# A change to a kernel

A Trainium2 kernel in raw Bass. Each change is traced through the code before it is run; then its result is given, and at the end why.

## The inputs

From the reference program:

~~~python
kernel_name = 'mk_xattn_ffn_d1_seqx_r4_77f853'
~~~

The reference program's inputs, by name, type and shape:

~~~text
x: float32 [8, 256, 256]
ctx_1024: float32 [8, 256, 256]
mask_BxS2_ik1: int32 [8, 256]
L0_ffn_w1_w: float32 [1024, 256]
L0_ffn_w1_s: float32 [1024]
L0_ffn_w2_w: float32 [1024, 256]
L0_ffn_w2_s: float32 [1024]
L0_ffn_h1_w: float32 [1024, 1024]
L0_ffn_h1_s: float32 [1024]
L0_ffn_h2_w: float32 [1024, 1024]
L0_ffn_h2_s: float32 [1024]
L0_ffn_w3_w: float32 [256, 1024]
L0_ffn_w3_s: float32 [256]
~~~

## The kernel

This version passes the check below. Parts that the changes do not touch are left out, as marked.

~~~python
from contextlib import ExitStack
import concourse.bass as bass
from concourse import mybir
F32 = mybir.dt.float32
F32R = mybir.dt.float32r
BF16 = mybir.dt.bfloat16
I32 = mybir.dt.int32
U16 = mybir.dt.uint16
ALU = mybir.AluOpType
ACT = mybir.ActivationFunctionType
AXIS = mybir.AxisListType
P = 128
BATCH, SEQ, EMB, HID = 8, 256, 256, 1024
PAIR = 2
TOK = PAIR * SEQ
TILES = BATCH // PAIR
ROWS = TOK // P
EC = EMB // P
HC = HID // P
KEYS = P + SEQ
EPS = 1e-5
SCALE = float(EMB) ** -0.5
MASKED = -5.0e35
FLOOR = -1.0e35
PIECE = 1024
GU_P = 2 * EC * HID // PIECE
H_P = HC * HID // PIECE
DOWN_P = HC * EMB // PIECE
PIECES = GU_P + 2 * H_P + DOWN_P
HID1_CHUNKS = ((0, 3), (3, 5), (5, 8))
HID2_CHUNKS = ((0, 3), (3, 5), (5, 8))
GATE_UP_A, GATE_UP_B, GATE_UP_C, HID1A, HID1B, HID1C, HID2A, HID2B, LAST = range(9)
FLAG_ENDS = (1, 2, 4, 7, 9, 12, 15, 17, PIECES)
FLAG_PIECES = tuple(zip((0, *FLAG_ENDS), FLAG_ENDS))
RING = 6
CH = 3 * HC
FIRST_ROWS = (1, 0, 3, 2)
def xattn_ffn(nc, x, ctx_rows_d, ctx_cols_d, mask_d, weights_d, scales_d, down_scale_d, out):
    staged_d = nc.dram_tensor("weights_staged", [PIECES, P, PIECE], F32).ap()
    x_v = x.rearrange("(t r p) d -> t p r d", p=P, r=ROWS)
    ctx_v = ctx_rows_d.rearrange("(t r p) d -> t p r d", p=P, r=ROWS)
    out_v = out.rearrange("(t r p) d -> t p r d", p=P, r=ROWS)
    stack = ExitStack()
    with stack:
        def sb(name, shape, dt=F32):
            return stack.enter_context(nc.sbuf_tensor(name, shape, dt))
        def sem(name):
            return stack.enter_context(nc.semaphore(name))
# ... lines 49 to 53 left out
        x_in = sb("x_in", [P, ROWS, EMB])
        x_attn = sb("x_attn", [P, ROWS, EMB])
        residual = sb("residual", [P, ROWS, EMB])
        ctx_rows = sb("ctx_rows", [P, ROWS, EMB])
        ctx_cols = sb("ctx_cols", [P, EC, TOK])
        mask = sb("mask", [P, PAIR, KEYS])
        work = sb("work", [P, ROWS * EMB])
        turned = sb("turned", [P, EC * TOK])
# ... lines 62 to 65 left out
        ident = sb("ident", [P, P])
        tri = sb("tri", [P, PAIR, P])
# ... lines 68 to 73 left out
        mean_var = sb("mean_var", [P, ROWS, 2])
        var_eps = sb("var_eps", [P, ROWS])
        rstd = sb("rstd", [P, ROWS])
        minus_half = sb("minus_half", [P, ROWS])
        row_max = sb("row_max", [P, ROWS])
        neg_max = sb("neg_max", [P, ROWS])
        row_sum = sb("row_sum", [P, ROWS])
# ... lines 81 to 83 left out
        xn = work[:].rearrange("p (r d) -> p r d", r=ROWS)
        probs = work[:, 0:PAIR * KEYS].rearrange("p (b k) -> p b k", b=PAIR)
        q_cols = turned[:].rearrange("p (b c t) -> p b c t", b=PAIR, c=EC)
        test_out = scaled[:].rearrange("p n d -> p (n d)").bitcast(BF16)
        xn_first = act32[:, 0:2].rearrange("p n (r d) -> p (n r) d", d=EMB)
        first_pieces = [h_hi[1][:, 2 * n:2 * n + 2].rearrange("p c t -> p (c t)") for n in range(2)]
        raw_pieces = [gate[:].rearrange("p n t -> p (n t)"), residual[:].rearrange("p r d -> p (r d)")]
        probs_t = turned[:, 0:PAIR * KEYS].rearrange("p (b k) -> p b k", b=PAIR)
        gate_scale, up_scale, h1_scale, h2_scale = (scales[:, n] for n in range(4))
        att = [stack.enter_context(nc.psum_tensor(f"att{n}", [P, 512], F32)) for n in range(2)]
        ring = [stack.enter_context(nc.psum_tensor(f"ring{n}", [P, 512], F32)) for n in range(RING)]
        first_bank = [ring[0], ring[1], att[0], att[1]]
        staged = [sem(f"staged{n}") for n in range(PIECES)]
        loaded = [sem(f"loaded{n}") for n in range(PIECES)]
        scales_in = sem("scales_in")
        down_scale_in = sem("down_scale_in")
        x_loaded = [sem(f"x_loaded{b}") for b in range(PAIR)]
        ctx_cols_in = sem("ctx_cols_in")
        ctx_rows_in = sem("ctx_rows_in")
        mask_loaded = sem("mask_loaded")
        out_stored = sem("out_stored")
        ident_made = sem("ident_made")
        idle_made = sem("idle_made")
        tri_made = sem("tri_made")
        pool_step = sem("pool_step")
        rstd_ready = sem("rstd_ready")
        ones_made = sem("ones_made")
# ... lines 111 to 121 left out
        moments = sem("moments")
        xn_ready = sem("xn_ready")
        maxed = sem("maxed")
        mask_step = sem("mask_step")
        mask_made = sem("mask_made")
        neg_ready = sem("neg_ready")
        inv_ready = sem("inv_ready")
# ... lines 129 to 141 left out
        gate_mm = sem("gate_mm")
        raw_in = [sem(f"raw_in{n}") for n in range(2)]
        first_copied = sem("first_copied")
        first_stats = sem("first_stats")
        first_moments = sem("first_moments")
        first_rstd = sem("first_rstd")
        first_dev = [sem(f"first_dev{r}") for r in range(ROWS)]
        first_turned = sem("first_turned")
        first_q = [sem(f"first_q{r}") for r in range(ROWS)]
        first_scores = [sem(f"first_scores{r}") for r in range(ROWS)]
        first_maxed = sem("first_maxed")
# ... lines 153 to 171 left out
        def probs_cols(r):
            return slice(0, P) if r % 2 == 0 else slice(P, KEYS)
        def key_cols(q):
            return slice(0, P) if q == 0 else slice(P, KEYS)
        block = stack.enter_context(nc.Block())
        @block.sync
        def _(sp):
            def load_queries(t):
                for b in range(PAIR):
                    rows = slice(2 * b, 2 * b + 2)
                    sp.dma_start(x_in[:, rows], x_v[t][:, rows]).then_inc(x_loaded[b], 16)
            def load_keys(t):
                sp.dma_start(ctx_cols[:], ctx_cols_d[t]).then_inc(ctx_cols_in, 16)
            def load_mask(t):
                sp.dma_start(mask[:, :, P:KEYS].bitcast(I32), mask_d[t].partition_broadcast(P)).then_inc(mask_loaded, 16)
            def load_values(t):
                sp.dma_start(ctx_rows[:], ctx_v[t]).then_inc(ctx_rows_in, 16)
            def load_next(t):
                sp.wait_ge(x_attn_done, ROWS * t)
                load_queries(t)
                load_keys(t)
                load_mask(t)
                load_values(t)
            def stage(n):
                sp.dma_start(staged_d[n], weights_d[n]).then_inc(staged[n], 16)
# ... lines 197 to 203 left out
            def load_raw(n):
                sp.dma_start(raw_pieces[n], weights_d[n]).then_inc(raw_in[n], 16)
            load_queries(0)
            load_mask(0)
            load_keys(0)
            load_raw(0)
            load_values(0)
            load_raw(1)
            stage(2)
# ... lines 213 to 239 left out
        def _(pool):
            steps = [0]
            def chain(ins):
                ins.then_inc(pool_step, 1)
                steps[0] += 1
                pool.wait_ge(pool_step, steps[0])
            chain(nc.gpsimd.memset(ident[:], 0.0))
            nc.gpsimd.affine_select(out=ident[:], in_=ident[:], compare_op=ALU.not_equal, fill=1.0, base=0,
                                    pattern=[[-1, P]], channel_multiplier=1).then_inc(ident_made, 1)
            chain(nc.gpsimd.memset(minus_half[:], -0.5))
            chain(nc.gpsimd.memset(tri[:], 0.0))
            chain(nc.gpsimd.affine_select(out=tri[:], in_=tri[:], compare_op=ALU.is_ge, fill=MASKED, base=0,
                                          pattern=[[0, PAIR], [-1, P]], channel_multiplier=1))
            nc.gpsimd.memset(ones[:], 1.0).then_inc(ones_made, 1)
            def make_mask(t):
                pool.wait_ge(mask_loaded, 16 * (t + 1))
                chain(nc.gpsimd.tensor_scalar(mask[:, :, P:KEYS], mask[:, :, P:KEYS].bitcast(I32), 0.0, MASKED,
                                              ALU.is_equal, ALU.mult))
                nc.gpsimd.tensor_tensor(mask[:, :, 2 * P:KEYS], mask[:, :, 2 * P:KEYS], tri[:], op=ALU.add
                                        ).then_inc(mask_made, 1)
                nc.gpsimd.tensor_tensor(mask[:, :, 0:P], mask[:, :, P:2 * P], tri[:], op=ALU.add
                                        ).then_inc(mask_made, 1)
            def rstd_of(cols):
                chain(nc.gpsimd.tensor_scalar(var_eps[:, cols], mean_var[:, cols, 1], 1.0, EPS, ALU.mult, ALU.add))
                return nc.gpsimd.tensor_tensor(rstd[:, cols], var_eps[:, cols], minus_half[:, cols], op=ALU.pow)
            def make_rstd(t, norm):
                pool.wait_ge(moments, ROWS * (2 * (t - 1) + norm + 1))
                rstd_of(slice(0, ROWS)).then_inc(rstd_ready, 1)
            def first_rstd_of(rows, count):
                pool.wait_ge(first_moments, count)
                rstd_of(slice(min(rows), max(rows) + 1)).then_inc(first_rstd, len(rows))
            def first_weights(n):
                pool.wait_ge(raw_in[n], 16)
                nc.gpsimd.tensor_copy(first_pieces[n], raw_pieces[n]).then_inc(first_copied, 1)
            make_mask(0)
            first_rstd_of((0, 1), 2)
            first_rstd_of((2, 3), 4)
            first_weights(0)
            first_rstd_of((1,), 5)
            first_rstd_of((0,), 6)
            first_weights(1)
            first_rstd_of((2, 3), 8)
# ... lines 282 to 286 left out
        def _(act):
            def test_piece(n, piece=None, landed=None):
                act.wait_ge(landed or loaded[n], 16)
                if n:
                    act.wait_ge(low_summed, n)
                low = (weights[:, n] if piece is None else piece).bitcast(U16)[:, 0:2 * PIECE:2]
                nc.scalar.activation(test_out, low, ACT.Copy, accum_out=low_sums[:, n:n + 1]
                                     ).then_inc(low_summed, 1)
# ... lines 295 to 299 left out
            def first_deviation(r, count):
                act.wait_ge(first_moments, count)
                nc.scalar.activation(xn[:, r], x_in[:, r], ACT.Identity, bias=mean_var[:, r, 0:1], scale=-1.0
                                     ).then_inc(first_dev[r], 1)
            def first_queries(r):
                act.wait_ge(first_turned, FIRST_ROWS.index(r) + 1)
                b, q = divmod(r, 2)
                nc.scalar.activation(q_cols[:, b, :, q * P:(q + 1) * P],
                                     first_bank[r][:, 0:EMB].rearrange("p (c t) -> p c t", c=EC), ACT.Copy,
                                     scale=-SCALE).then_inc(first_q[r], 1)
            def first_exponentials(r):
                act.wait_ge(first_neg[r], 1)
                cols = probs[:, r // 2, probs_cols(r)]
                nc.scalar.activation(cols, cols, ACT.Exp, bias=neg_max[:, r:r + 1], scale=rstd[:, r:r + 1],
                                     accum_out=row_sum[:, r:r + 1]).then_inc(first_probs[r], 1)
            def first_evacuate_probs(r):
                act.wait_ge(first_probs_turned[r], 1)
                cols = probs_cols(r)
                nc.scalar.activation(probs_t[:, r // 2, cols], first_bank[r][:, cols], ACT.Copy
                                     ).then_inc(first_probs_t[r], 1)
            def first_split(r):
                act.wait_ge(first_xn_turned[r], 1)
                nc.scalar.activation(xn_hi[:, :, r * P:(r + 1) * P],
                                     first_bank[r][:, 0:EMB].rearrange("p (c t) -> p c t", c=EC), ACT.Copy
                                     ).then_inc(first_xn_hi[r], 1)
# ... lines 325 to 366 left out
            def tile(t, tests=None, more=True):
                tests = tests or {}
                first_layer(t, tests.get("first layer", []))
                for layer in range(2):
                    for c in range(HC):
                        gelu(t, layer, c)
                        if (layer, c) == (0, 1):
                            set_residual(t)
                        for n in tests.get((layer, c), []):
                            test_piece(n)
                        if more and (layer, c) == (0, HID1_CHUNKS[1][1] - 1):
                            evacuate_q(t + 1)
                        if more and (layer, c) == (0, HC - 1):
                            exponentials(t + 1)
                if more:
                    split_xn(t + 1)
                    load_table(1, ACT.Silu)
            def load_table(n, function):
                nc.scalar.activation(table_out[:, n:n + 1], zero_col[:], function)
            act.wait_ge(down_free, ROWS)
            load_table(0, ACT.Exp)
            first_deviation(1, 1)
            first_queries(1)
            first_queries(0)
            first_deviation(3, 3)
            first_deviation(2, 4)
            first_exponentials(1)
            first_exponentials(0)
            first_evacuate_probs(0)
            test_piece(0, raw_pieces[0], raw_in[0])
            first_exponentials(3)
            first_evacuate_probs(3)
            test_piece(1, raw_pieces[1], raw_in[1])
            first_exponentials(2)
            first_split(1)
            first_evacuate_probs(2)
            first_split(0)
            load_table(1, ACT.Silu)
            first_split(3)
            first_split(2)
            for n in range(*FLAG_PIECES[GATE_UP_C]):
                test_piece(n)
            act.wait_ge(scales_in, 16)
            tests = {"first layer": list(range(*FLAG_PIECES[HID1A]))}
            after = ((0, 0), (0, 0), (0, 1), (0, 1), (0, 2), (0, 3), (0, 4), (0, 5), (0, 6), (0, 7),
# ... lines 412 to 419 left out
        def _(dve):
            def norm_stats(r, src):
                nc.vector.bn_stats(out=stats[:, r], in_=src[:, r]).then_inc(stats_step, 1)
            def wait_stats(t, norm, r):
                dve.wait_ge(stats_step, ROWS * (2 * (t - 1) + norm) + r + 1)
            def norm_moments(r):
                nc.vector.bn_aggr(out=mean_var[:, r], in_=stats[:, r]).then_inc(moments, 1)
# ... lines 427 to 432 left out
                nc.vector.tensor_scalar(xn[:, r], src[:, r], mean_var[:, r, 0:1], factor,
                                        ALU.subtract, ALU.mult).then_inc(xn_ready, 1)
            def wait_scores(t):
                dve.wait_ge(mask_made, 2 * (t + 1))
                dve.wait_ge(rstd_ready, 2 * t - 1)
                dve.wait_ge(scores_done, PAIR * t)
            def mask_and_max(t, b):
# ... lines 440 to 472 left out
            def lo_part(t, n, buf, c):
                nc.vector.tensor_tensor(h_lo[buf][:, c], act32[:, n % 3], h_hi[buf][:, c].bitcast(F32),
                                        op=ALU.subtract).then_inc(split, 1)
            def first_moments_of(r, src, count):
                nc.vector.bn_stats(out=stats[:, r], in_=src[:, r]).then_inc(first_stats, 1)
                dve.wait_ge(first_stats, count)
                nc.vector.bn_aggr(out=mean_var[:, r], in_=stats[:, r]).then_inc(first_moments, 1)
            def first_deviation(r, count):
                dve.wait_ge(first_moments, count)
                nc.vector.tensor_scalar(xn[:, r], x_in[:, r], mean_var[:, r, 0:1], -1.0, ALU.subtract, ALU.mult
                                        ).then_inc(first_dev[r], 1)
            def first_queries(r):
                dve.wait_ge(first_turned, FIRST_ROWS.index(r) + 1)
                b, q = divmod(r, 2)
                nc.vector.tensor_scalar(q_cols[:, b, :, q * P:(q + 1) * P],
                                        first_bank[r][:, 0:EMB].rearrange("p (c t) -> p c t", c=EC), -SCALE, None,
                                        ALU.mult).then_inc(first_q[r], 1)
            def first_max(r):
                dve.wait_ge(first_scores[r], 1)
                nc.vector.tensor_tensor_reduce(out=probs[:, r // 2, probs_cols(r)],
                                               in0=first_bank[r][:, 0:(r % 2 + 1) * P],
                                               in1=mask[:, r // 2, probs_cols(r)], scale=1.0, scalar=FLOOR,
                                               op0=ALU.add, op1=ALU.max, accum_out=row_max[:, r:r + 1]
                                               ).then_inc(first_maxed, 1)
                dve.wait_ge(first_maxed, FIRST_ROWS.index(r) + 1)
                nc.vector.scalar_tensor_tensor(out=neg_max[:, r:r + 1], in0=row_max[:, r:r + 1], scalar=-1.0,
                                               in1=rstd[:, r:r + 1], op0=ALU.mult, op1=ALU.mult
                                               ).then_inc(first_neg[r], 1)
            def first_evacuate_probs(r):
                dve.wait_ge(first_probs_turned[r], 1)
                cols = probs_cols(r)
                nc.vector.tensor_copy(probs_t[:, r // 2, cols], first_bank[r][:, cols]).then_inc(first_probs_t[r], 1)
            def first_inverse(rows, count):
                for r in rows:
                    dve.wait_ge(first_probs[r], 1)
                cols = slice(min(rows), max(rows) + 1)
                nc.vector.reciprocal(inv_sum[:, cols], row_sum[:, cols]).then_inc(first_inv, 1)
                dve.wait_ge(first_inv, count)
            def first_attention(r, count):
                dve.wait_ge(first_attended[r], 1)
                nc.vector.scalar_tensor_tensor(out=x_attn[:, r], in0=first_bank[r][:, 0:EMB], scalar=inv_sum[:, r:r + 1],
                                               in1=x_in[:, r], op0=ALU.mult, op1=ALU.add).then_inc(x_attn_done, 1)
                dve.wait_ge(x_attn_done, FIRST_ROWS.index(r) + 1)
                first_moments_of(r, x_attn, count)
            def first_normalise(r, count):
                dve.wait_ge(first_rstd, count)
                nc.vector.tensor_scalar(xn_first[:, r], x_attn[:, r], mean_var[:, r, 0:1], rstd[:, r:r + 1],
                                        ALU.subtract, ALU.mult).then_inc(first_xn[r], 1)
            def first_split(r):
                dve.wait_ge(first_xn_hi[r], 1)
                toks = slice(r * P, (r + 1) * P)
                nc.vector.tensor_tensor(xn_lo[:, :, toks], first_bank[r][:, 0:EMB].rearrange("p (c t) -> p c t", c=EC),
                                        xn_hi[:, :, toks].bitcast(F32), op=ALU.subtract).then_inc(xn_split, 1)
            def take_flag(flag):
                dve.wait_ge(flag_mm, flag + 1)
                nc.vector.tensor_reduce(seg_flags[0:1, flag:flag + 1], flag_bank(flag)[0:1], axis=AXIS.X, op=ALU.add
                                        ).then_inc(flag_ready, 1)
# ... lines 530 to 610 left out
            nc.vector.memset(zero_col[:], 0.0).then_inc(down_free, ROWS)
            nc.vector.memset(h_lo[0][:, 0].bitcast(F32), 0.0).then_inc(idle_made, 1)
            dve.wait_ge(x_loaded[0], 16)
            first_moments_of(1, x_in, 1)
            first_moments_of(0, x_in, 2)
            first_deviation(0, 2)
            dve.wait_ge(x_loaded[1], 16)
            first_moments_of(3, x_in, 3)
            first_moments_of(2, x_in, 4)
            dve.wait_ge(mask_made, 2)
            dve.wait_ge(first_rstd, 2)
            first_max(1)
            first_max(0)
            first_queries(3)
            first_queries(2)
            first_evacuate_probs(1)
            dve.wait_ge(first_rstd, 4)
            first_max(3)
            first_inverse((0, 1), 1)
            first_attention(1, 5)
            first_attention(0, 6)
            first_max(2)
            first_normalise(1, 5)
            first_split(1)
            first_normalise(0, 6)
            first_inverse((2, 3), 2)
            first_split(0)
            take_flag(GATE_UP_A)
            first_attention(3, 7)
            first_attention(2, 8)
            take_flag(GATE_UP_B)
            for r in (3, 2):
                first_normalise(r, 8)
            for r in (3, 2):
                first_split(r)
            dve.wait_ge(scales_in, 16)
# ... lines 647 to 651 left out
        def _(pe):
# ... lines 653 to 658 left out
                            ins = nc.tensor.transpose(att[b][:, at:at + P], xn[:, r, c * P:(c + 1) * P], ident[:])
                    ins.then_inc(done, 1)
            def scores(t):
                pe.wait_ge(ctx_cols_in, 16 * (t + 1))
                for b in range(PAIR):
                    pe.wait_ge(q_evacuated, PAIR * (t - 1) + b + 1)
                    for q in range(2):
                        cols = key_cols(q)
                        for c in range(EC):
                            ins = nc.tensor.matmul(att[b][:, cols], q_cols[:, b, c, q * P:(q + 1) * P],
                                                   ctx_cols[:, c, b * SEQ:b * SEQ + (q + 1) * P],
                                                   start=(c == 0), stop=(c == EC - 1))
                    ins.then_inc(scores_done, 1)
            def turn_probs(t, b):
                pe.wait_ge(probs_ready, ROWS * (t - 1) + 2 * b + 2)
                for n in range(KEYS // P):
                    ins = nc.tensor.transpose(att[b][:, n * P:(n + 1) * P], probs[:, b, n * P:(n + 1) * P],
                                              ident[:])
                ins.then_inc(probs_turned, 1)
# ... lines 678 to 716 left out
            def hidden(t, layer, chunks, dt):
                src = layer % 2
                for c in chunks:
                    if c == 0 and layer == 0:
                        pe.wait_ge(gated, HC * t + HC - 2)
                    elif c == 0:
                        pe.wait_ge(gelu_done, 2 * HC * t + HC - RING + 1)
                    elif c >= RING:
                        pe.wait_ge(gelu_done, 2 * HC * t + HC * layer + c - RING + 1)
                    bank = ring[(2 * HC + HC * layer + c) % RING]
                    for k in range(HC):
                        if c == 0:
                            pe.wait_ge(split, CH * t + HC * layer + k + 1)
                        w = weights[:, GU_P + H_P * layer + c, k * P:(k + 1) * P].bitcast(dt)
                        for part in (h_hi[src], h_lo[src]):
                            ins = nc.tensor.matmul(bank[:], w, part[:, k].bitcast(dt),
                                                   start=(k == 0 and part is h_hi[src]),
                                                   stop=(k == HC - 1 and part is h_lo[src]))
                    ins.then_inc(hid_mm, 1)
# ... lines 736 to 753 left out
            def segment(flag, products):
                pe.wait_ge(flag_ready, flag + 1)
                if flag in (GATE_UP_A, GATE_UP_B):
                    pe.wait_ge(first_copied, flag + 1)
                value = pe.value_load(seg_flags[0:1, flag:flag + 1].bitcast(I32), min_val=0, max_val=2**31 - 1)
                with pe.If(value == 0):
                    products(F32R)
                with pe.Else():
                    products(F32)
            def sum_flag(flag):
                first, end = FLAG_PIECES[flag]
                pe.wait_ge(low_summed, end)
                nc.tensor.matmul(flag_bank(flag), ones[:], low_sums[:, first:end], start=True, stop=True
                                 ).then_inc(flag_mm, 1)
            def first_tile():
                gate_up = lambda flag, chunks, b=None: segment(flag, lambda dt: gate_and_up(0, chunks, dt, b))
                hid1 = lambda flag, *chunks: segment(flag, lambda dt: hidden(0, 0, chunks, dt))
                hid2 = lambda flag, *chunks: segment(flag, lambda dt: hidden(0, 1, chunks, dt))
                gate_up(GATE_UP_A, (0, 1), 0)
                sum_flag(GATE_UP_B)
                gate_up(GATE_UP_B, (2,), 0)
                first_turn_xn(3)
                first_turn_xn(2)
                gate_up(GATE_UP_A, (0, 1), 1)
                gate_up(GATE_UP_B, (2,), 1)
                gate_up(GATE_UP_B, (3,))
                sum_flag(GATE_UP_C)
                gate_up(GATE_UP_C, (4, 5))
                sum_flag(HID1A)
                gate_up(GATE_UP_C, (6, 7))
# ... lines 784 to 838 left out
            def stay_busy(n):
                for _ in range(n):
                    nc.tensor.matmul(ring[RING - 1][:], h_lo[0][:, 0, 0:P], h_lo[0][:, 0], start=True, stop=True)
            def first_turn(r):
                pe.wait_ge(first_dev[r], 1)
                for c in range(EC):
                    ins = nc.tensor.transpose(first_bank[r][:, c * P:(c + 1) * P], xn[:, r, c * P:(c + 1) * P], ident[:])
                ins.then_inc(first_turned, 1)
            def first_score(r):
                b, q = divmod(r, 2)
                pe.wait_ge(first_q[r], 1)
                for c in range(EC):
                    ins = nc.tensor.matmul(first_bank[r][:, 0:(q + 1) * P], q_cols[:, b, c, q * P:(q + 1) * P],
                                           ctx_cols[:, c, b * SEQ:b * SEQ + (q + 1) * P],
                                           start=(c == 0), stop=(c == EC - 1))
                ins.then_inc(first_scores[r], 1)
            def first_turn_probs(r):
                cols = probs_cols(r)
                pe.wait_ge(first_probs[r], 1)
                for at in range(cols.start, cols.stop, P):
                    ins = nc.tensor.transpose(first_bank[r][:, at:at + P], probs[:, r // 2, at:at + P], ident[:])
                ins.then_inc(first_probs_turned[r], 1)
            def first_attend(r):
                b, q = divmod(r, 2)
                cols = probs_cols(r)
                pe.wait_ge(first_probs_t[r], 1)
                for k in range(q + 1):
                    at = cols.start + k * P
                    ins = nc.tensor.matmul(first_bank[r][:, 0:EMB], probs_t[:, b, at:at + P], ctx_rows[:, 2 * b + k],
                                           start=(k == 0), stop=(k == q))
                ins.then_inc(first_attended[r], 1)
            def first_turn_xn(r):
                pe.wait_ge(first_xn[r], 1)
                for c in range(EC):
                    ins = nc.tensor.transpose(first_bank[r][:, c * P:(c + 1) * P], xn_first[:, r, c * P:(c + 1) * P],
                                              ident[:])
                ins.then_inc(first_xn_turned[r], 1)
            pe.wait_ge(idle_made, 1)
            stay_busy(7)
            pe.wait_ge(ident_made, 1)
            first_turn(1)
            first_turn(0)
            pe.wait_ge(ctx_cols_in, 16)
            first_score(1)
            first_score(0)
            first_turn(3)
            first_turn(2)
            stay_busy(2)
            first_turn_probs(1)
            first_score(3)
            first_turn_probs(0)
            pe.wait_ge(ctx_rows_in, 16)
            first_attend(1)
            first_score(2)
            first_attend(0)
            first_turn_probs(3)
            stay_busy(2)
            first_attend(3)
            stay_busy(4)
            first_turn_xn(1)
            first_turn_probs(2)
            stay_busy(2)
            first_turn_xn(0)
            first_attend(2)
            pe.wait_ge(ones_made, 1)
            sum_flag(GATE_UP_A)
            first_tile()
            for t in range(1, TILES - 1):
                tile(t)
            tile(TILES - 1, more=False)
def kernel(**inputs):
# ... lines 910 to 912 left out
    def chunked(w, chunks):
        w = np.asarray(w)
        return w.reshape(chunks, -1, w.shape[1] // P, P).transpose(0, 3, 2, 1)
    x = np.asarray(inputs["x"]).reshape(BATCH * SEQ, EMB)
    ctx = np.asarray(inputs["ctx_1024"])
    key_mask = np.asarray(inputs["mask_BxS2_ik1"])
    gate_up = np.stack([chunked(inputs["L0_ffn_w1_w"], HC), chunked(inputs["L0_ffn_w2_w"], HC)], axis=2)
    gate_up = gate_up.reshape(GU_P, 2, P, PIECE // 2).transpose(0, 2, 1, 3).reshape(GU_P, P, PIECE)
    hidden = [chunked(inputs[f"L0_ffn_h{n}_w"], HC).reshape(H_P, P, PIECE) for n in (1, 2)]
    down = chunked(inputs["L0_ffn_w3_w"], 1).reshape(P, DOWN_P, PIECE).transpose(1, 0, 2)
    scales = np.stack([np.asarray(inputs[f"L0_ffn_{n}_s"]).reshape(HC, P).T for n in ("w1", "w2", "h1", "h2")], axis=1)
    arrays = {
        "in_x": x,
        "in_ctx_rows": ctx.reshape(BATCH * SEQ, EMB),
        "in_ctx_cols": ctx.reshape(TILES, TOK, EC, P).transpose(0, 3, 2, 1),
        "in_mask": key_mask.reshape(TILES, PAIR, SEQ),
        "in_weights": np.concatenate([gate_up, *hidden, down]),
        "in_scales": scales,
# ... lines 931 to 934 left out
    args = [nc.dram_tensor(k, a.shape, mybir.dt.from_np(a.dtype), kind="ExternalInput").ap() for k, a in arrays.items()]
    out = nc.dram_tensor("out_dram", (BATCH * SEQ, EMB), F32, kind="ExternalOutput").ap()
# ... lines 937 to 940 left out
~~~

## The check

Each version is built for the chip and then run in the instruction-level simulator with its race detector on. The run must end, and the outputs must be finite and agree with the reference within bounds. A version can fail by a data race, a semaphore race, a deadlock, NaN or inf, wrong values, a read of memory that it has not written, or a refusal by the build. The simulator fills memory that was never written with NaN and refuses most reads of bytes that still belong to an earlier tile. The race detector takes semaphore waits and drains, with what follows from them, as order. Queue order serves between TensorE's matmuls and transposes, except in the row-tile case below; on another engine it does not order a compute instruction's write after an earlier compute instruction's read, whatever the distance. It also counts as data races, when nothing orders them, two engines on one PSUM bank and 32-partition quadrant, reads included; two matmuls from different row tiles of one tiling mode into one bank and quadrant; and two Pool instructions in which different Q7 cores both read or both write the same 16 partitions, the cores being counted from each operand's start partition. A wait on an engine's compute instruction covers its earlier compute instructions. Most reads of SBUF or PSUM bytes last written under another tensor's name are refused, padding included.

## Change 1, to the kernel above

~~~diff
--- before.py
+++ after.py
@@ -20,7 +20,7 @@
 KEYS = P + SEQ
 EPS = 1e-5
 SCALE = float(EMB) ** -0.5
-MASKED = -5.0e35
+MASKED = -2.0 ** 118
 FLOOR = -1.0e35
 PIECE = 1024
 GU_P = 2 * EC * HID // PIECE
@@ -37,8 +37,6 @@
 FIRST_ROWS = (1, 0, 3, 2)
 def xattn_ffn(nc, x, ctx_rows_d, ctx_cols_d, mask_d, weights_d, scales_d, down_scale_d, out):
     staged_d = nc.dram_tensor("weights_staged", [PIECES, P, PIECE], F32).ap()
-    x_v = x.rearrange("(t r p) d -> t p r d", p=P, r=ROWS)
-    ctx_v = ctx_rows_d.rearrange("(t r p) d -> t p r d", p=P, r=ROWS)
     out_v = out.rearrange("(t r p) d -> t p r d", p=P, r=ROWS)
     stack = ExitStack()
     with stack:
@@ -55,7 +53,7 @@
         x_attn = sb("x_attn", [P, ROWS, EMB])
         residual = sb("residual", [P, ROWS, EMB])
         ctx_rows = sb("ctx_rows", [P, ROWS, EMB])
-        ctx_cols = sb("ctx_cols", [P, EC, TOK])
+        ctx_cols = sb("ctx_cols", [P, PAIR, EC, SEQ])
         mask = sb("mask", [P, PAIR, KEYS])
         work = sb("work", [P, ROWS * EMB])
         turned = sb("turned", [P, EC * TOK])
@@ -74,6 +72,7 @@
         mean_var = sb("mean_var", [P, ROWS, 2])
         var_eps = sb("var_eps", [P, ROWS])
         rstd = sb("rstd", [P, ROWS])
+        neg_rstd = sb("neg_rstd", [P, ROWS])
         minus_half = sb("minus_half", [P, ROWS])
         row_max = sb("row_max", [P, ROWS])
         neg_max = sb("neg_max", [P, ROWS])
@@ -85,6 +84,10 @@
         probs = work[:, 0:PAIR * KEYS].rearrange("p (b k) -> p b k", b=PAIR)
         q_cols = turned[:].rearrange("p (b c t) -> p b c t", b=PAIR, c=EC)
         test_out = scaled[:].rearrange("p n d -> p (n d)").bitcast(BF16)
+        first_mask = test_out[0:1, 0:PAIR * SEQ].rearrange("p (b k) -> p b k", b=PAIR)
+        first_ones = test_out[0:1, 512:512 + P]
+        first_tri = test_out[:, 640:640 + P]
+        first_ident = test_out[:, 768:768 + P]
         xn_first = act32[:, 0:2].rearrange("p n (r d) -> p (n r) d", d=EMB)
         first_pieces = [h_hi[1][:, 2 * n:2 * n + 2].rearrange("p c t -> p (c t)") for n in range(2)]
         raw_pieces = [gate[:].rearrange("p n t -> p (n t)"), residual[:].rearrange("p r d -> p (r d)")]
@@ -93,18 +96,18 @@
         att = [stack.enter_context(nc.psum_tensor(f"att{n}", [P, 512], F32)) for n in range(2)]
         ring = [stack.enter_context(nc.psum_tensor(f"ring{n}", [P, 512], F32)) for n in range(RING)]
         first_bank = [ring[0], ring[1], att[0], att[1]]
+        first_turn_bank = [ring[3], ring[2], ring[3], ring[2]]
         staged = [sem(f"staged{n}") for n in range(PIECES)]
         loaded = [sem(f"loaded{n}") for n in range(PIECES)]
         scales_in = sem("scales_in")
         down_scale_in = sem("down_scale_in")
         x_loaded = [sem(f"x_loaded{b}") for b in range(PAIR)]
-        ctx_cols_in = sem("ctx_cols_in")
+        ctx_cols_in = [sem(f"ctx_cols_in{b}") for b in range(PAIR)]
         ctx_rows_in = sem("ctx_rows_in")
         mask_loaded = sem("mask_loaded")
         out_stored = sem("out_stored")
         ident_made = sem("ident_made")
         idle_made = sem("idle_made")
-        tri_made = sem("tri_made")
         pool_step = sem("pool_step")
         rstd_ready = sem("rstd_ready")
         ones_made = sem("ones_made")
@@ -122,7 +125,6 @@
         moments = sem("moments")
         xn_ready = sem("xn_ready")
         maxed = sem("maxed")
-        mask_step = sem("mask_step")
         mask_made = sem("mask_made")
         neg_ready = sem("neg_ready")
         inv_ready = sem("inv_ready")
@@ -142,6 +144,8 @@
         gate_mm = sem("gate_mm")
         raw_in = [sem(f"raw_in{n}") for n in range(2)]
         first_copied = sem("first_copied")
+        first_consts = sem("first_consts")
+        first_masked = sem("first_masked")
         first_stats = sem("first_stats")
         first_moments = sem("first_moments")
         first_rstd = sem("first_rstd")
@@ -179,13 +183,14 @@
             def load_queries(t):
                 for b in range(PAIR):
                     rows = slice(2 * b, 2 * b + 2)
-                    sp.dma_start(x_in[:, rows], x_v[t][:, rows]).then_inc(x_loaded[b], 16)
+                    sp.dma_start(x_in[:, rows], x[t, b]).then_inc(x_loaded[b], 16)
             def load_keys(t):
-                sp.dma_start(ctx_cols[:], ctx_cols_d[t]).then_inc(ctx_cols_in, 16)
+                for b in range(PAIR):
+                    sp.dma_start(ctx_cols[:, b], ctx_cols_d[t, b]).then_inc(ctx_cols_in[b], 16)
             def load_mask(t):
                 sp.dma_start(mask[:, :, P:KEYS].bitcast(I32), mask_d[t].partition_broadcast(P)).then_inc(mask_loaded, 16)
             def load_values(t):
-                sp.dma_start(ctx_rows[:], ctx_v[t]).then_inc(ctx_rows_in, 16)
+                sp.dma_start(ctx_rows[:], ctx_rows_d[t]).then_inc(ctx_rows_in, 16)
             def load_next(t):
                 sp.wait_ge(x_attn_done, ROWS * t)
                 load_queries(t)
@@ -204,8 +209,8 @@
             def load_raw(n):
                 sp.dma_start(raw_pieces[n], weights_d[n]).then_inc(raw_in[n], 16)
             load_queries(0)
-            load_mask(0)
             load_keys(0)
+            sp.wait_ge(x_loaded[0], 16)
             load_raw(0)
             load_values(0)
             load_raw(1)
@@ -246,10 +251,14 @@
             chain(nc.gpsimd.memset(ident[:], 0.0))
             nc.gpsimd.affine_select(out=ident[:], in_=ident[:], compare_op=ALU.not_equal, fill=1.0, base=0,
                                     pattern=[[-1, P]], channel_multiplier=1).then_inc(ident_made, 1)
+            pool.wait_ge(ident_made, 1)
             chain(nc.gpsimd.memset(minus_half[:], -0.5))
             chain(nc.gpsimd.memset(tri[:], 0.0))
             chain(nc.gpsimd.affine_select(out=tri[:], in_=tri[:], compare_op=ALU.is_ge, fill=MASKED, base=0,
                                           pattern=[[0, PAIR], [-1, P]], channel_multiplier=1))
+            nc.gpsimd.memset(first_ones, 1.0).then_inc(first_consts, 1)
+            nc.gpsimd.tensor_copy(first_tri, tri[:, 0]).then_inc(first_consts, 1)
+            nc.gpsimd.tensor_copy(first_ident, ident[:]).then_inc(first_consts, 1)
             nc.gpsimd.memset(ones[:], 1.0).then_inc(ones_made, 1)
             def make_mask(t):
                 pool.wait_ge(mask_loaded, 16 * (t + 1))
@@ -267,15 +276,27 @@
                 rstd_of(slice(0, ROWS)).then_inc(rstd_ready, 1)
             def first_rstd_of(rows, count):
                 pool.wait_ge(first_moments, count)
-                rstd_of(slice(min(rows), max(rows) + 1)).then_inc(first_rstd, len(rows))
+                cols = slice(min(rows), max(rows) + 1)
+                if count > ROWS:
+                    rstd_of(cols).then_inc(first_rstd, 1)
+                else:
+                    chain(rstd_of(cols))
+                    nc.gpsimd.tensor_scalar(neg_rstd[:, cols], rstd[:, cols], -1.0, 0.0, ALU.mult, ALU.add
+                                            ).then_inc(first_rstd, 1)
+            def first_mask_of(b):
+                if b == 0:
+                    pool.wait_ge(mask_loaded, 16)
+                nc.gpsimd.tensor_scalar(first_mask[:, b], mask[0:1, b, 0:SEQ].bitcast(I32), 0.0, MASKED,
+                                        ALU.is_equal, ALU.mult).then_inc(first_masked, 1)
             def first_weights(n):
                 pool.wait_ge(raw_in[n], 16)
                 nc.gpsimd.tensor_copy(first_pieces[n], raw_pieces[n]).then_inc(first_copied, 1)
-            make_mask(0)
+            first_mask_of(0)
+            first_mask_of(1)
             first_rstd_of((0, 1), 2)
             first_rstd_of((2, 3), 4)
+            first_rstd_of((1,), 5)
             first_weights(0)
-            first_rstd_of((1,), 5)
             first_rstd_of((0,), 6)
             first_weights(1)
             first_rstd_of((2, 3), 8)
@@ -305,12 +326,11 @@
                 act.wait_ge(first_turned, FIRST_ROWS.index(r) + 1)
                 b, q = divmod(r, 2)
                 nc.scalar.activation(q_cols[:, b, :, q * P:(q + 1) * P],
-                                     first_bank[r][:, 0:EMB].rearrange("p (c t) -> p c t", c=EC), ACT.Copy,
+                                     first_turn_bank[r][:, 0:EMB].rearrange("p (c t) -> p c t", c=EC), ACT.Copy,
                                      scale=-SCALE).then_inc(first_q[r], 1)
             def first_exponentials(r):
                 act.wait_ge(first_neg[r], 1)
-                cols = probs[:, r // 2, probs_cols(r)]
-                nc.scalar.activation(cols, cols, ACT.Exp, bias=neg_max[:, r:r + 1], scale=rstd[:, r:r + 1],
+                nc.scalar.activation(probs[:, r // 2, probs_cols(r)], first_bank[r][:, 0:(r % 2 + 1) * P], ACT.Exp, bias=neg_max[:, r:r + 1], scale=rstd[:, r:r + 1],
                                      accum_out=row_sum[:, r:r + 1]).then_inc(first_probs[r], 1)
             def first_evacuate_probs(r):
                 act.wait_ge(first_probs_turned[r], 1)
@@ -383,29 +403,30 @@
                     load_table(1, ACT.Silu)
             def load_table(n, function):
                 nc.scalar.activation(table_out[:, n:n + 1], zero_col[:], function)
+            act.dma_start(mask[0:1, :, 0:SEQ].bitcast(I32), mask_d[0:1]).then_inc(mask_loaded, 16)
             act.wait_ge(down_free, ROWS)
             load_table(0, ACT.Exp)
             first_deviation(1, 1)
+            first_deviation(0, 2)
             first_queries(1)
             first_queries(0)
-            first_deviation(3, 3)
             first_deviation(2, 4)
+            first_queries(3)
             first_exponentials(1)
             first_exponentials(0)
-            first_evacuate_probs(0)
             test_piece(0, raw_pieces[0], raw_in[0])
             first_exponentials(3)
             first_evacuate_probs(3)
+            first_exponentials(2)
+            first_evacuate_probs(2)
             test_piece(1, raw_pieces[1], raw_in[1])
-            first_exponentials(2)
             first_split(1)
-            first_evacuate_probs(2)
             first_split(0)
             load_table(1, ACT.Silu)
+            test_piece(2)
             first_split(3)
             first_split(2)
-            for n in range(*FLAG_PIECES[GATE_UP_C]):
-                test_piece(n)
+            test_piece(3)
             act.wait_ge(scales_in, 16)
             tests = {"first layer": list(range(*FLAG_PIECES[HID1A]))}
             after = ((0, 0), (0, 0), (0, 1), (0, 1), (0, 2), (0, 3), (0, 4), (0, 5), (0, 6), (0, 7),
@@ -473,8 +494,9 @@
             def lo_part(t, n, buf, c):
                 nc.vector.tensor_tensor(h_lo[buf][:, c], act32[:, n % 3], h_hi[buf][:, c].bitcast(F32),
                                         op=ALU.subtract).then_inc(split, 1)
-            def first_moments_of(r, src, count):
+            def first_stats_of(r, src):
                 nc.vector.bn_stats(out=stats[:, r], in_=src[:, r]).then_inc(first_stats, 1)
+            def first_moments_of(r, count):
                 dve.wait_ge(first_stats, count)
                 nc.vector.bn_aggr(out=mean_var[:, r], in_=stats[:, r]).then_inc(first_moments, 1)
             def first_deviation(r, count):
@@ -485,18 +507,16 @@
                 dve.wait_ge(first_turned, FIRST_ROWS.index(r) + 1)
                 b, q = divmod(r, 2)
                 nc.vector.tensor_scalar(q_cols[:, b, :, q * P:(q + 1) * P],
-                                        first_bank[r][:, 0:EMB].rearrange("p (c t) -> p c t", c=EC), -SCALE, None,
+                                        first_turn_bank[r][:, 0:EMB].rearrange("p (c t) -> p c t", c=EC), -SCALE, None,
                                         ALU.mult).then_inc(first_q[r], 1)
             def first_max(r):
                 dve.wait_ge(first_scores[r], 1)
-                nc.vector.tensor_tensor_reduce(out=probs[:, r // 2, probs_cols(r)],
-                                               in0=first_bank[r][:, 0:(r % 2 + 1) * P],
-                                               in1=mask[:, r // 2, probs_cols(r)], scale=1.0, scalar=FLOOR,
-                                               op0=ALU.add, op1=ALU.max, accum_out=row_max[:, r:r + 1]
-                                               ).then_inc(first_maxed, 1)
-                dve.wait_ge(first_maxed, FIRST_ROWS.index(r) + 1)
-                nc.vector.scalar_tensor_tensor(out=neg_max[:, r:r + 1], in0=row_max[:, r:r + 1], scalar=-1.0,
-                                               in1=rstd[:, r:r + 1], op0=ALU.mult, op1=ALU.mult
+                nc.vector.tensor_reduce(row_max[:, r:r + 1], first_bank[r][:, 0:(r % 2 + 1) * P], axis=AXIS.X,
+                                        op=ALU.max).then_inc(first_maxed, 1)
+            def first_neg_max(r, count):
+                dve.wait_ge(first_maxed, count)
+                nc.vector.scalar_tensor_tensor(out=neg_max[:, r:r + 1], in0=row_max[:, r:r + 1], scalar=FLOOR,
+                                               in1=neg_rstd[:, r:r + 1], op0=ALU.max, op1=ALU.mult
                                                ).then_inc(first_neg[r], 1)
             def first_evacuate_probs(r):
                 dve.wait_ge(first_probs_turned[r], 1)
@@ -508,12 +528,13 @@
                 cols = slice(min(rows), max(rows) + 1)
                 nc.vector.reciprocal(inv_sum[:, cols], row_sum[:, cols]).then_inc(first_inv, 1)
                 dve.wait_ge(first_inv, count)
-            def first_attention(r, count):
+            def first_attention(r):
                 dve.wait_ge(first_attended[r], 1)
                 nc.vector.scalar_tensor_tensor(out=x_attn[:, r], in0=first_bank[r][:, 0:EMB], scalar=inv_sum[:, r:r + 1],
                                                in1=x_in[:, r], op0=ALU.mult, op1=ALU.add).then_inc(x_attn_done, 1)
+            def first_attention_stats(r):
                 dve.wait_ge(x_attn_done, FIRST_ROWS.index(r) + 1)
-                first_moments_of(r, x_attn, count)
+                first_stats_of(r, x_attn)
             def first_normalise(r, count):
                 dve.wait_ge(first_rstd, count)
                 nc.vector.tensor_scalar(xn_first[:, r], x_attn[:, r], mean_var[:, r, 0:1], rstd[:, r:r + 1],
@@ -611,36 +632,51 @@
             nc.vector.memset(zero_col[:], 0.0).then_inc(down_free, ROWS)
             nc.vector.memset(h_lo[0][:, 0].bitcast(F32), 0.0).then_inc(idle_made, 1)
             dve.wait_ge(x_loaded[0], 16)
-            first_moments_of(1, x_in, 1)
-            first_moments_of(0, x_in, 2)
-            first_deviation(0, 2)
+            first_stats_of(1, x_in)
+            first_stats_of(0, x_in)
+            first_moments_of(1, 1)
+            first_moments_of(0, 2)
             dve.wait_ge(x_loaded[1], 16)
-            first_moments_of(3, x_in, 3)
-            first_moments_of(2, x_in, 4)
-            dve.wait_ge(mask_made, 2)
+            first_stats_of(3, x_in)
+            first_stats_of(2, x_in)
+            first_moments_of(3, 3)
+            first_moments_of(2, 4)
+            first_deviation(3, 3)
+            first_max(1)
+            dve.wait_ge(first_rstd, 1)
+            first_neg_max(1, 1)
+            first_queries(2)
+            first_max(0)
+            first_neg_max(0, 2)
             dve.wait_ge(first_rstd, 2)
-            first_max(1)
-            first_max(0)
-            first_queries(3)
-            first_queries(2)
+            first_max(3)
             first_evacuate_probs(1)
-            dve.wait_ge(first_rstd, 4)
-            first_max(3)
+            first_neg_max(3, 3)
+            first_max(2)
+            first_evacuate_probs(0)
+            first_neg_max(2, 4)
             first_inverse((0, 1), 1)
-            first_attention(1, 5)
-            first_attention(0, 6)
-            first_max(2)
-            first_normalise(1, 5)
+            first_attention(1)
+            first_attention_stats(1)
+            first_moments_of(1, 5)
+            first_attention(0)
+            first_attention_stats(0)
+            first_moments_of(0, 6)
+            take_flag(GATE_UP_A)
+            first_normalise(1, 3)
+            first_inverse((2, 3), 2)
+            first_attention(3)
+            first_normalise(0, 4)
+            first_attention_stats(3)
             first_split(1)
-            first_normalise(0, 6)
-            first_inverse((2, 3), 2)
+            first_attention(2)
+            first_moments_of(3, 7)
             first_split(0)
-            take_flag(GATE_UP_A)
-            first_attention(3, 7)
-            first_attention(2, 8)
+            first_attention_stats(2)
+            first_moments_of(2, 8)
             take_flag(GATE_UP_B)
             for r in (3, 2):
-                first_normalise(r, 8)
+                first_normalise(r, 5)
             for r in (3, 2):
                 first_split(r)
             dve.wait_ge(scales_in, 16)
@@ -659,14 +695,14 @@
                             ins = nc.tensor.transpose(att[b][:, at:at + P], xn[:, r, c * P:(c + 1) * P], ident[:])
                     ins.then_inc(done, 1)
             def scores(t):
-                pe.wait_ge(ctx_cols_in, 16 * (t + 1))
                 for b in range(PAIR):
+                    pe.wait_ge(ctx_cols_in[b], 16 * (t + 1))
                     pe.wait_ge(q_evacuated, PAIR * (t - 1) + b + 1)
                     for q in range(2):
                         cols = key_cols(q)
                         for c in range(EC):
                             ins = nc.tensor.matmul(att[b][:, cols], q_cols[:, b, c, q * P:(q + 1) * P],
-                                                   ctx_cols[:, c, b * SEQ:b * SEQ + (q + 1) * P],
+                                                   ctx_cols[:, b, c, 0:(q + 1) * P],
                                                    start=(c == 0), stop=(c == EC - 1))
                     ins.then_inc(scores_done, 1)
             def turn_probs(t, b):
@@ -770,14 +806,13 @@
                 hid1 = lambda flag, *chunks: segment(flag, lambda dt: hidden(0, 0, chunks, dt))
                 hid2 = lambda flag, *chunks: segment(flag, lambda dt: hidden(0, 1, chunks, dt))
                 gate_up(GATE_UP_A, (0, 1), 0)
-                sum_flag(GATE_UP_B)
-                gate_up(GATE_UP_B, (2,), 0)
                 first_turn_xn(3)
                 first_turn_xn(2)
+                gate_up(GATE_UP_B, (2,), 0)
                 gate_up(GATE_UP_A, (0, 1), 1)
                 gate_up(GATE_UP_B, (2,), 1)
+                sum_flag(GATE_UP_C)
                 gate_up(GATE_UP_B, (3,))
-                sum_flag(GATE_UP_C)
                 gate_up(GATE_UP_C, (4, 5))
                 sum_flag(HID1A)
                 gate_up(GATE_UP_C, (6, 7))
@@ -841,16 +876,25 @@
                     nc.tensor.matmul(ring[RING - 1][:], h_lo[0][:, 0, 0:P], h_lo[0][:, 0], start=True, stop=True)
             def first_turn(r):
                 pe.wait_ge(first_dev[r], 1)
+                if r >= 2:
+                    pe.wait_ge(first_q[r - 2], 1)
                 for c in range(EC):
-                    ins = nc.tensor.transpose(first_bank[r][:, c * P:(c + 1) * P], xn[:, r, c * P:(c + 1) * P], ident[:])
+                    ins = nc.tensor.transpose(first_turn_bank[r][:, c * P:(c + 1) * P], xn[:, r, c * P:(c + 1) * P], ident[:])
                 ins.then_inc(first_turned, 1)
+            def first_mask_in(b):
+                pe.wait_ge(first_masked, b + 1)
+                for q in (1, 0):
+                    bank = first_bank[2 * b + q]
+                    nc.tensor.matmul(bank[:, 0:(q + 1) * P], first_ones, first_mask[:, b, 0:(q + 1) * P],
+                                     start=True, stop=False)
+                    nc.tensor.matmul(bank[:, q * P:(q + 1) * P], first_ident, first_tri, start=False, stop=False)
             def first_score(r):
                 b, q = divmod(r, 2)
+                pe.wait_ge(ctx_cols_in[b], 16)
                 pe.wait_ge(first_q[r], 1)
                 for c in range(EC):
                     ins = nc.tensor.matmul(first_bank[r][:, 0:(q + 1) * P], q_cols[:, b, c, q * P:(q + 1) * P],
-                                           ctx_cols[:, c, b * SEQ:b * SEQ + (q + 1) * P],
-                                           start=(c == 0), stop=(c == EC - 1))
+                                           ctx_cols[:, b, c, 0:(q + 1) * P], start=False, stop=(c == EC - 1))
                 ins.then_inc(first_scores[r], 1)
             def first_turn_probs(r):
                 cols = probs_cols(r)
@@ -874,34 +918,36 @@
                                               ident[:])
                 ins.then_inc(first_xn_turned[r], 1)
             pe.wait_ge(idle_made, 1)
-            stay_busy(7)
+            stay_busy(6)
             pe.wait_ge(ident_made, 1)
+            pe.wait_ge(first_consts, 3)
+            first_mask_in(0)
             first_turn(1)
+            first_mask_in(1)
             first_turn(0)
-            pe.wait_ge(ctx_cols_in, 16)
             first_score(1)
-            first_score(0)
             first_turn(3)
             first_turn(2)
-            stay_busy(2)
+            first_score(0)
+            first_score(3)
             first_turn_probs(1)
-            first_score(3)
+            first_score(2)
             first_turn_probs(0)
             pe.wait_ge(ctx_rows_in, 16)
             first_attend(1)
-            first_score(2)
-            first_attend(0)
-            first_turn_probs(3)
-            stay_busy(2)
-            first_attend(3)
-            stay_busy(4)
-            first_turn_xn(1)
-            first_turn_probs(2)
-            stay_busy(2)
-            first_turn_xn(0)
-            first_attend(2)
             pe.wait_ge(ones_made, 1)
             sum_flag(GATE_UP_A)
+            stay_busy(1)
+            first_turn_probs(3)
+            first_attend(0)
+            first_attend(3)
+            first_turn_probs(2)
+            first_turn_xn(1)
+            first_attend(2)
+            stay_busy(1)
+            sum_flag(GATE_UP_B)
+            first_turn_xn(0)
+            stay_busy(3)
             first_tile()
             for t in range(1, TILES - 1):
                 tile(t)
@@ -913,7 +959,7 @@
     def chunked(w, chunks):
         w = np.asarray(w)
         return w.reshape(chunks, -1, w.shape[1] // P, P).transpose(0, 3, 2, 1)
-    x = np.asarray(inputs["x"]).reshape(BATCH * SEQ, EMB)
+    x = np.asarray(inputs["x"]).reshape(TILES, PAIR, PAIR, P, EMB).transpose(0, 1, 3, 2, 4)
     ctx = np.asarray(inputs["ctx_1024"])
     key_mask = np.asarray(inputs["mask_BxS2_ik1"])
     gate_up = np.stack([chunked(inputs["L0_ffn_w1_w"], HC), chunked(inputs["L0_ffn_w2_w"], HC)], axis=2)
@@ -923,8 +969,8 @@
     scales = np.stack([np.asarray(inputs[f"L0_ffn_{n}_s"]).reshape(HC, P).T for n in ("w1", "w2", "h1", "h2")], axis=1)
     arrays = {
         "in_x": x,
-        "in_ctx_rows": ctx.reshape(BATCH * SEQ, EMB),
-        "in_ctx_cols": ctx.reshape(TILES, TOK, EC, P).transpose(0, 3, 2, 1),
+        "in_ctx_rows": ctx.reshape(TILES, ROWS, P, EMB).transpose(0, 2, 1, 3),
+        "in_ctx_cols": ctx.reshape(TILES, PAIR, SEQ, EC, P).transpose(0, 1, 4, 3, 2),
         "in_mask": key_mask.reshape(TILES, PAIR, SEQ),
         "in_weights": np.concatenate([gate_up, *hidden, down]),
         "in_scales": scales,
~~~

### Trace

1. Hunks in order.
- MASKED becomes -2^118.
- x_v and ctx_v go; host arrays are laid out in advance.
- ctx_cols becomes [P, PAIR, EC, SEQ] with one semaphore per b.
- neg_rstd is added.
- first_mask, first_ones, first_tri and first_ident are views of test_out (tensor `scaled`).
- first_turn_bank uses ring[3] and ring[2]. tri_made and mask_step go; first_consts and first_masked arrive.
- SP: new loads, and tile 0 no longer calls load_mask(0).
- Pool: constants, neg_rstd, first_mask_of; `make_mask(0)` goes; first_rstd counts change.
- ACT: a mask DMA of one partition, Exp from PSUM, reordered calls.
- DVE: stats and moments are split, max and neg_max are split, `dve.wait_ge(mask_made, 2)` goes, reordered calls.
- PE: masks enter by matmul, scores accumulate, reordered turns, flags and stay_busy.
- Host: x, ctx_rows and ctx_cols are transposed.

2. Do the layouts agree? x is [4, 2, 128, 2, 256], so `x[t, b]` is [128, 2, 256], matching x_in[:, 2b:2b+2]. ctx_rows_d[t] is [128, 4, 256]. ctx_cols_d[t, b] is [128, 2, 256] and fills ctx_cols[:, b]. `ctx_cols[:, b, c, 0:(q + 1) * P]` picks the same keys as before. For t=1 each ctx_cols_in[b] reaches 32, as `16 * (t + 1)` asks.

3. Constants in test_out: columns 0:512 mask, 512:640 ones, 640:768 tri, 768:896 ident, so no overlap. tri is ready through chain, ident through `pool.wait_ge(ident_made, 1)`. PE waits for first_consts 3 and first_masked b+1. -2^118 is exact in bf16. ACT's test_piece(0) overwrites these bytes, but it follows first_exponentials(0), whose first_neg[0] follows first_scores[0], and that follows first_mask_in(1) in the TensorE queue. The overwrite is ordered.

4. PSUM: first_mask_in opens ring[1], ring[0], att[1], att[0] with start=True over columns 0:(q+1)*128. The tri matmul and scores then use start=False on columns whose bits are set, so they add; the Trainium skill's PSUM page states that rule. Turns go to ring[2], ring[3], ring[2], ring[3]; the third and fourth wait for first_q[1] and first_q[0]. The Exp read of a bank follows first_neg[r], hence DVE's max read. These accesses are ordered.

5. Aliases in work and turned: exp of r=1 writes work 128:384, over xn rows 0 and 1; first_scores[1] follows both turns on PE. r=3 writes 512:768 (xn[2]) after score 3, which follows first_turn(2). r=2 writes 384:512 (xn[1]), also late enough. probs_t r=1 covers turned 128:384, b=0 queries, after scores 1 and 0; r=3 covers 512:768, and first_turn_probs(3) follows score 2. No open read remains.

6. Counts in the first layer. first_rstd: 1 for (0,1), 2 for (2,3), 3 for (1,), 4 for (0,), 5 for the last pair. DVE waits 1, 2, then normalises at 3, 4, 5, in agreement. first_moments: 1, 0, 3, 2 give 4, then rows 1, 0, 3, 2 give 5 to 8; first_stats rises in the same order. first_maxed is read at 1, 2, 3, 4 in the order 1, 0, 3, 2. The rewrite of rstd[:, 1] waits for first_moments 5, after attention(1), hence after Exp of row 1 and after the neg_rstd read. These close.

7. Flags: sum_flag(GATE_UP_B) now precedes the segment that waits on flag A. first_turn_xn(1) in front of it needs first_xn[1], which DVE issues after take_flag(A). flag_bank and gate_and_up are left out, so whether stay_busy's ring[5] meets a flag bank cannot be read here.

8. mask_loaded: ACT's DMA gives 16, and load_mask(1) gives 32. Pool's make_mask(1) waits 16*2 = 32, which agrees. load_mask(1) comes after SP's wait for x_attn_done 4, so the DMA that overwrites mask follows Pool's read of row 0.

9. Who else counted the removed make_mask(0)? Only make_mask shows increments of mask_made, two per call: `.then_inc(mask_made, 1)` twice. Previously call 0 gave 2 and call 1 gave 4. The unchanged DVE helper reads:
`dve.wait_ge(mask_made, 2 * (t + 1))`
For t=1 that asks 4. The sibling waits, `rstd_ready, 2 * t - 1` = 1 and `scores_done, PAIR * t` = 2, already start from tile 1; the mask wait does not. first_mask_of increments first_masked instead, and no hunk touches wait_scores or make_mask. After the change make_mask(1) leaves mask_made at 2.

10. Can make_mask(2) supply the missing two? It waits mask_loaded 48, which needs load_mask(2), inside load_next(2). SP there first runs `sp.wait_ge(x_attn_done, ROWS * t)` = 8. Tile 0 gives 4; the other 4 come from tile 1's attention, which needs tile 1's probabilities and so its masked maxima on DVE, behind wait_scores(1). The cycle is DVE waiting on Pool, Pool on SP's DMA, SP on DVE. The Pool loop at lines 282 to 286 and the callers of wait_scores are left out, but they are untouched, and the old count of exactly 2*(t+1) matches one make_mask per tile from 0.

11. Weighing. The first layer of tile 0 appears sound: aliases, banks and counts close. The unseen flag bank is only a possibility. The missing pair of mask_made increments is met on every schedule as soon as DVE prepares tile 1's scores. The forecast is a run that stops with DVE held at mask_made 4 while the semaphore stands at 2.

Verdict before the run: it deadlocks (chance of passing: 4 in 100).

### Result

The version deadlocked.

~~~text
DeadlockException: Deadlock detected!
simulate(): machine quiescent with 60 timeline(s) still parked — deadlock:
  core 0 I-136: parked on SemWait { wait: SyncWait { sync_type: semaphore, id: 177, ant_name: Some("x_attn_done"), wait_mode: sem_ge_imm, wait_value: Some(8), wait_reg: None }, receive_overhead_ns: 0 }
  core 0 I-2433: parked on SemWait { wait: SyncWait { sync_type: semaphore, id: 181, ant_name: Some("split"), wait_mode: sem_ge_imm, wait_value: Some(16), wait_reg: None }, receive_overhead_ns: 29 }
  core 0 I-243: parked on SemWait { wait: SyncWait { sync_type: semaphore, id: 169, ant_name: Some("moments"), wait_mode: sem_ge_imm, wait_value: Some(8), wait_reg: None }, receive_overhead_ns: 35 }
~~~

## Trying a fix

Steps 9 and 10 found this. SP parked at x_attn_done 8 is load_next(2), and Pool at moments 8 is make_rstd(1, 1): both need DVE, held for mask_made 4 with only 2 given. The wait must count from tile 1; restoring make_mask(0) would undo the change.

~~~diff
--- before.py
+++ after.py
@@ -455,5 +455,5 @@
                                         ALU.subtract, ALU.mult).then_inc(xn_ready, 1)
             def wait_scores(t):
-                dve.wait_ge(mask_made, 2 * (t + 1))
+                dve.wait_ge(mask_made, 2 * t)
                 dve.wait_ge(rstd_ready, 2 * t - 1)
                 dve.wait_ge(scores_done, PAIR * t)
~~~

With 2 * t, tile 1 waits for 2 and each later tile for two more, exactly what make_mask gives. The increments of make_mask(t + 1) follow load_next(t + 1), which follows tile t's attention and so this wait, so no semaphore race opens. The risk is a fault in tile 0 or later that the deadlock hid, since several orders rest on left-out lines; tile 0's printed orders closed in the trace. Chance of passing: 86 in 100.

The patched version passed the check.

The run confirms that the deadlock is gone and the check passes; the patched version was not run on a chip. The patch cures the fault: each tile still waits for its own two `make_mask` increments. Restoring `make_mask(0)` would undo only a part of the change, not "the change", and would need `load_mask(0)` back too. Placing the wait on `x_attn_done` in `load_next(2)` and the wait on `moments` on Pool guesses at left-out callers.

## Why change 1 failed

A semaphore threshold must be reachable from the increments that remain. That rule follows from the code, and the Trainium skill's page on debugging hangs lists an unsatisfiable set of semaphore waits as a cause of kernel hangs, so a chip would hang too (not run). Before the change, the two increments of `make_mask(0)` made the count in `wait_scores` reachable: `2 * (t + 1)` included them.

The trace in hindsight. Steps 9 and 10 decided it: threshold 4 against 2, and `make_mask(2)` unable to help.

Step 10 is likely wrong in one link, "Pool on SP's DMA". Pool likely stops in `make_rstd(1, 1)`, before `make_mask(2)`; both waits need tile 1's attention, so the cycle stands.

Step 7's doubt about a flag bank rested on left-out lines; the simulator's pass of the patched version raised no conflict there; that is a result of the simulator, not of a chip. Step 10 inferred the Pool loop and the callers of `wait_scores`, whose lines are left out.

To carry over. When a change removes a call that increments a cumulative semaphore, recount every later wait on that semaphore, such as `2 * (t + 1)`, against the calls that remain.
